# A change to a kernel

A Trainium2 kernel in raw Bass. Each change is traced through the code before it is run; then its result is given, and at the end why.

## The inputs

From the reference program:

~~~python
kernel_name = 'mk_prb_d1_jaxref_r8_c2b5ee'
~~~

The reference program's inputs, by name, type and shape:

~~~text
L0_attn_x: float32 [16, 256, 128]
L0_attn_Wq: float32 [128, 128]
L0_attn_bq: float32 [128]
L0_attn_Wk: float32 [128, 128]
L0_attn_bk: float32 [128]
L0_attn_Wv: float32 [128, 128]
L0_attn_bv: float32 [128]
L0_attn_Wq2: float32 [128, 128]
L0_attn_bq2: float32 [128]
L0_attn_Wk2: float32 [128, 128]
L0_attn_bk2: float32 [128]
L0_attn_Wv2: float32 [128, 128]
L0_attn_bv2: float32 [128]
L0_attn_Wo: float32 [128, 128]
L0_attn_bo: float32 [128]
L0_attn_gamma: float32 [128]
L0_attn_beta: float32 [128]
L0_ffn_wg: float32 [64, 128]
L0_ffn_shared_w1: float32 [768, 128]
L0_ffn_shared_w2: float32 [128, 384]
L0_ffn_expert_w1: float32 [64, 768, 128]
L0_ffn_expert_w2: float32 [64, 128, 384]
~~~

## The kernel

This version passes the check below. Parts that the changes do not touch are left out, as marked.

~~~python
import concourse.bass as bass
from concourse import mybir
from contextlib import ExitStack
def at_least(engine, semaphore, count):
    if count > 0:
        engine.wait_ge(semaphore, count)
def block_kernel(nc, x, weights_d, vectors_d, shared_w, expert_w, const_d, out):
    fp32, fp16, bf16, i32 = mybir.dt.float32, mybir.dt.float16, mybir.dt.bfloat16, mybir.dt.int32
    ALU, ACT, AX = mybir.AluOpType, mybir.ActivationFunctionType, mybir.AxisListType
    P = 128
    B, L, D = x.shape
    T = B * L
    NT = T // P
    TB = L // P
    E = expert_w.shape[0]
    M = 4
    NG = E // M
# ... lines 18 to 22 left out
    EPS_LN, EPS_ATT, EPS_QK = 1e-5, 1e-3, 1e-6
    LOW = -3.0e38
    RB = 4
    NR = NT // RB
    HALF = NT // 2
    EARLY = NT - NG
    assert NG == B and M * NT == P and P + REST == CAP and EARLY == 2 * NR
    ups = [('s', s) for s in range(EARLY)]
    for g in range(NG):
        ups += [('e', g, 0), ('e', g, 1), ('e', g, 2), ('s', EARLY + g), ('e', g, 3)]
    up_at = {u: n for n, u in enumerate(ups)}
    downs = [('s', s) for s in range(EARLY)]
    for g in range(NG + 1):
        downs += [('e', g - 1, 3)] * (g > 0)
        downs += [('e', g, 0), ('e', g, 1), ('e', g, 2), ('s', EARLY + g)] * (g < NG)
    down_at = {u: n for n, u in enumerate(downs)}
    x_uses = [('rows', r) for r in range(NR)] + [('before',), ('table', 0), ('table', 1), ('first', 0)]
    a_uses = [('counts', r) for r in range(NR)] + [('table', 0), ('table', 1)]
    q_uses = [('logits', r) for r in range(NR)]
    v_uses = [('fold',), ('fold bias',)]
    for g in range(NG):
        x_uses += [('pair', g)] + [('table', g + 2)] * (g + 2 < NG) + [('first', g + 1)] * (g + 1 < NG)
        a_uses += [('rest', g - 1), ('sum', g - 1)] * (g > 0) + [('same', g)] + [('table', g + 2)] * (g + 2 < NG)
        q_uses += [('qk', g), ('out', g), ('project', g)]
        v_uses += [('values', g), ('kq', g), ('out T', g)]
    a_uses += [('rest', NG - 1), ('sum', NG - 1)]
    x_at, a_at, q_at, v_at = ({u: n for n, u in enumerate(uses)} for uses in (x_uses, a_uses, q_uses, v_uses))
    scatters = [(0, 0), (0, 1)]
# ... lines 51 to 58 stand in the diff
            return ctx.enter_context(nc.sbuf_tensor(name, shape, dt))
        def sem(name):
            return ctx.enter_context(nc.semaphore(name))
# ... lines 62 to 64 left out
        cum_d = dram("cum_d", [E, NT, P], fp16)
# ... lines 66 to 80 left out
        before = sb("before", [P, P], fp16)
        slot = sb("slot", [P, CAP], fp16)
        ones, half = sb("ones", [P, P]), sb("half", [P, 8])
# ... lines 84 to 90 left out
        bo_b, gamma_b, beta_b = (vpack[:, k * D:(k + 1) * D] for k in range(2, 5))
# ... lines 92 to 96 left out
        x_sb = sb("x_sb", [P, NT, D])
        xn = sb("xn", [P, NT, D])
# ... lines 99 to 101 left out
        lg = sb("lg", [P, NT, E])
# ... lines 103 to 105 left out
        tsum, wt = sb("tsum", [P, NT]), sb("wt", [P, NT])
        cum = sb("cum", [E, 2, RB, P], fp16)
        cumL = sb("cumL", [P, NG, P], fp16)
        cumR = sb("cumR", [P, NG, M, P], fp16)
# ... lines 110 to 128 left out
        vrep, eq, dup_t = sb("vrep", [P, P]), sb("eq", [P, 2, P]), sb("dup_t", [P, P])
        dup, first_, vr = sb("dup", [P, 1]), sb("first", [P, 1]), sb("vr", [P, 1])
        u1, eu, f = (sb(n, [P, TB, 2 * D]) for n in ("u1", "eu", "f"))
# ... lines 132 to 140 stand in the diff
        s_const, s_w, s_vec, s_shw = sem("const_in"), sem("weights_in"), sem("vectors_in"), sem("shared_in")
        s_ident, s_wg = sem("ident_in"), sem("gate_weights_in")
        x_in = [sem(f"x_in{r}") for r in range(NR)]
# ... lines 144 to 146 left out
        cumL_in, cumR_in = [sem(f"cumL_in{k}") for k in range(2)], [sem(f"cumR_in{k}") for k in range(2)]
        w_in = [[sem(f"expert_in{p}_{m}") for m in range(M)] for p in range(2)]
        g_in = [[sem(f"gathered{p}_{m}") for m in range(M + 1)] for p in range(2)]
        s_sc = [sem(f"scattered{m}") for m in range(M + 1)]
        acc_in = [[sem(f"acc_in{k}_{h}") for h in range(M)] for k in range(2)]
        out_sem = sem("out_done")
        half_set, fill_set, ones_set, cumR_set, cast_done = (sem(n) for n in
# ... lines 154 to 158 left out
        topm_ready, lgm_ready, etop_ready, ex_ready, tsum_ready, wt_ready, gw_ready = (sem(n) for n in
            ("topm_ready", "logits_less_max", "exp_top_ready", "exp_ready", "tsum_ready", "wt_ready", "gw_ready"))
# ... lines 161 to 164 left out
        x_full, x_done, a_full, a_done, q_full, q_done, v_full, v_done, y_full, y_done = (sem(n) for n in
# ... lines 166 to 171 left out
        y_stat, y_aggr, var2_ready, rstd2_ready, yg_ready, res_done = (sem(n) for n in
# ... lines 173 to 190 left out
        def _(sp):
            def x_block(r):
                sp.dma_start(x_sb[:, tiles(r), :], xr[:, tiles(r), :]).then_inc(x_in[r], 16)
            def expert_weights(g):
                for m in range(M):
                    sp.dma_start(ew[g % 2][m][:, :], expert_w[M * g + m, :, :]).then_inc(w_in[g % 2][m], 16)
            x_block(0)
            sp.dma_start(cpack[:, 0:P], const_d[:, 0:P]).then_inc(s_ident, 16)
            x_block(1)
            sp.dma_start(wpack[:, 7 * D:], weights_d[:, 7 * D:]).then_inc(s_wg, 16)
            sp.dma_start(shw[:, :], shared_w).then_inc(s_shw, 16)
            x_block(2)
            x_block(3)
            sp.dma_start(cpack[:, P:], const_d[:, P:]).then_inc(s_const, 16)
            x_block(4)
            sp.dma_start(wpack[:, 0:7 * D], weights_d[:, 0:7 * D]).then_inc(s_w, 16)
            x_block(5)
            sp.dma_start(vpack[:, :], vectors_d.partition_broadcast(P)).then_inc(s_vec, 16)
            x_block(6)
            x_block(7)
            expert_weights(0)
            fills = [(a, t, k) for a, t in zip(acc, (betas, zeros)) for k in range(0, (T + P) * D // P, 1024)]
            def fill(a, t, k):
# ... lines 214 to 224 stand in the diff
            def gates_store(h):
                sp.wait_ge(gw_ready, h + 1)
                n = slice(HALF * h, HALF * h + HALF)
                sp.dma_start(xng_g[:, n, :], lg[:, n, :]).then_inc(gw_out[h], 16)
            for r in range(NR):
                sp.wait_ge(xn_ready, RB * (r + 1))
                sp.dma_start(xng_x[:, tiles(r), :], xn[:, tiles(r), :]).then_inc(xn_out[r], 16)
                if r == 2:
                    sp.wait_ge(fill_set, 2)
                    sp.dma_start(xng[T:T + P, :], zeros[:, 0:ROW]).then_inc(acc_set, 16)
                if 2 <= r < 6:
                    for a, t, k in fills[3 * r - 6:3 * r - 3]:
                        fill(a, t, k)
                if r > 0:
                    cum_store(r - 1)
# ... lines 240 to 251 stand in the diff
            for g in range(2, NG):
                sp.wait_ge(a_full, a_at['rest', g - 2] + 1)
# ... lines 254 to 261 stand in the diff
            acc_load(0)
            acc_load(1)
            for r in range(0, NR, 2):
                sp.wait_ge(fin_done, r + 1)
                sp.dma_start(out_n[:, tiles(r), :], x_sb[:, tiles(r), :]).then_inc(out_sem, 16)
            sp.wait_ge(out_sem, 16 * NR)
        @block.gpsimd
        def _(pool):
            pool.memset(half[:, :], -0.5).then_inc(half_set, 1)
            pool.memset(zeros[:, :], 0.0).then_inc(fill_set, 1)
            def row_rstd(r):
# ... lines 273 to 275 left out
                pool.tensor_tensor(rstd[:, tiles(r)], var[:, tiles(r)], half[:, 0:RB], ALU.pow).then_inc(rstd_ready, 1)
                pool.wait_ge(rstd_ready, r + 1)
                pool.tensor_tensor(nb[:, tiles(r)], negm[:, tiles(r)], rstd[:, tiles(r)], ALU.mult).then_inc(nb_ready, 1)
            def offset(r):
                pool.wait_ge(xn_out[r], 16)
                pool.wait_ge(x_full, x_at['rows', r] + 1)
                pool.tensor_tensor(xn[:, tiles(r), :], xn[:, tiles(r), :], bo_b.unsqueeze(1).to_broadcast([P, RB, D]), ALU.add).then_inc(xb_ready, 1)
# ... lines 283 to 290 left out
            pool.tensor_copy(betas[:, :].rearrange("p (k d) -> p k d", d=D), beta_b.unsqueeze(1).to_broadcast([P, 8, D])).then_inc(fill_set, 1)
            row_rstd(4)
            pool.wait_ge(s_wg, 16)
            for k in range(2):
                pool.tensor_copy(brep[:, k, :], bcol[:, k:k + 1].to_broadcast([P, P])).then_inc(brep_done, 1)
# ... lines 296 to 311 stand in the diff
                pool.wait_ge(gw_out[h], 16)
            pool.wait_ge(acc_set, 16 * N_ACC)
            def gather(g, m):
# ... lines 315 to 322 left out
            def scatter(g, m):
                n = scatters.index((g, m))
                before_it = [u for u in scatters[:n] if adds_to[u] == adds_to[g, m]][-1:]
                for pg, pm in before_it:
                    pool.wait_ge(s_sc[pm], 16 * (pg + 1))
                if m < M:
                    pool.wait_ge(y_done, down_at['e', g, m] + 1)
                    src, idx = ys[:, m, :], idx_g[:, g % 4, m:m + 1]
                else:
                    pool.wait_ge(idxr_ready, g + 1)
                    pool.wait_ge(a_done, a_at['sum', g] + 1)
                    src, idx = ys[:, M + 1, :], idx_r[:, g % 2:g % 2 + 1]
# ... lines 335 to 343 stand in the diff
                if g > 0:
                    scatter(g - 1, 2)
                if g + 1 < NG:
# ... lines 347 to 354 stand in the diff
                if g + 1 < NG:
                    gather(g + 1, 2)
                if g > 0:
                    scatter(g - 1, M)
# ... lines 359 to 365 stand in the diff
        def _(act):
            def load_silu():
                act.activation(scrap[:, 0:1], half[:, 0:1], ACT.Silu)
            def load_exp():
                act.activation(scrap[:, 1:2], half[:, 0:1], ACT.Exp)
            def normalise(r):
                act.wait_ge(nb_ready, r + 1)
                for t in range(RB * r, RB * r + RB):
                    act.activation(xn[:, t, :], x_sb[:, t, :], ACT.Identity, scale=rstd[:, t:t + 1], bias=nb[:, t:t + 1]).then_inc(xn_ready, 1)
            def rows_copy(r):
                act.wait_ge(x_full, x_at['rows', r] + 1)
                act.activation(xT[:, r * RB * P:(r + 1) * RB * P], X[:, :], ACT.Copy).then_inc(x_done, 1)
            def logits_copy(r):
                act.wait_ge(q_full, q_at['logits', r] + 1)
                act.activation(lg[:, tiles(r), :].rearrange("p j e -> p (j e)"), AQ[:, 0:RB * E], ACT.Copy).then_inc(q_done, 1)
            def cum_copy(r):
                act.wait_ge(a_full, a_at['counts', r] + 1)
                if r > 1:
                    act.wait_ge(cum_out[r - 2], 16)
                act.activation(cum[:, r % 2, :, :].rearrange("e j t -> e (j t)"), A[0:E, :], ACT.Copy).then_inc(a_done, 1)
            def silu(unit):
                n = up_at[unit]
                width = P if unit[0] == 's' else CAP
                act.wait_ge(h2_full, n + 1)
                act.activation(si[:, n % 2, :, 0:width], h_view(n, 2, width), ACT.Silu).then_inc(si_done, 1)
            def exps(h):
                n = slice(HALF * h, HALF * h + HALF)
                act.wait_ge(topm_ready, h + 1)
                act.activation(topm[:, n, :], topm[:, n, :], ACT.Exp).then_inc(etop_ready, 1)
                act.wait_ge(lgm_ready, h + 1)
                act.activation(lg[:, n, :], lg[:, n, :], ACT.Exp).then_inc(ex_ready, 1)
            act.wait_ge(half_set, 1)
            load_silu()
# ... lines 399 to 401 left out
            for r in range(NR):
                logits_copy(r)
                silu(('s', r))
# ... lines 405 to 407 left out
                else:
                    cum_copy(r - 1)
                if r + 1 < NR:
                    rows_copy(r + 1)
                if r + 2 < NR:
                    normalise(r + 2)
# ... lines 414 to 427 stand in the diff
                act.activation(nar[:, :], X[:, 0:P + 2 * (M + 1)], ACT.Copy).then_inc(x_done, 1)
            def first_copy(g):
                p = g % 2
                act.wait_ge(x_full, x_at['first', g] + 1)
# ... lines 432 to 438 left out
            def y_copy(g, m):
                act.wait_ge(y_full, down_at['e', g, m] + 1)
                at_least(act, s_sc[m], 16 * g)
# ... lines 442 to 447 left out
            def sum_copy(g):
                act.wait_ge(a_full, a_at['sum', g] + 1)
                at_least(act, s_sc[M], 16 * g)
                act.activation(ys[:, M + 1, :], A[:, 0:P], ACT.Copy).then_inc(a_done, 1)
            def exp_of(a):
                act.wait_ge(q_done, q_at['qk', a] + 1)
                at_least(act, f_ready, a)
                act.activation(eu[:, :, :], u1[:, :, :], ACT.Exp, bias=cols[:, 7:8]).then_inc(eu_ready, 1)
            def values_copy(a):
                act.wait_ge(v_full, v_at['values', a] + 1)
                if a > 0:
                    act.wait_ge(q_full, q_at['out', a - 1] + 1)
                act.activation(vT[:, :], AV[:, 0:L], ACT.Identity, bias=bvc[:, 0:1]).then_inc(v_done, 1)
            def out_copy(a):
                act.wait_ge(v_full, v_at['out T', a] + 1)
# ... lines 463 to 487 stand in the diff
                    sum_copy(g - 1)
                y_copy(g, 1)
                silu(('s', EARLY + g))
# ... lines 491 to 497 stand in the diff
            y_copy(NG - 1, 3)
            rest_copy(NG - 1)
            sum_copy(NG - 1)
            for r in range(1, NR, 2):
                act.wait_ge(fin_done, r + 1)
                act.dma_start(out_n[:, tiles(r), :], x_sb[:, tiles(r), :]).then_inc(out_sem, 16)
# ... lines 504 to 510 stand in the diff
                    dve.bn_stats(st[:, t, :], x_sb[:, t, :]).then_inc(stat_d, 1)
                dve.wait_ge(stat_d, RB * (r + 1))
                for t in range(RB * r, RB * r + RB):
                    dve.bn_aggr(mv[:, t, :], st[:, t, :]).then_inc(aggr_d, 1)
                dve.wait_ge(aggr_d, RB * (r + 1))
                dve.tensor_scalar(var[:, tiles(r)], mv[:, tiles(r), 1], EPS_LN, None, ALU.add).then_inc(var_ready, 1)
                dve.tensor_scalar(negm[:, tiles(r)], mv[:, tiles(r), 0], -1.0, None, ALU.mult).then_inc(var_ready, 1)
            def shared_mul(s):
                n = up_at['s', s]
                dve.wait_ge(si_done, n + 1)
                dve.wait_ge(h1_full, n + 1)
                if s > 1:
                    dve.wait_ge(y_full, down_at['s', s - 2] + 1)
                dve.tensor_tensor(acs[:, s % 2, :, :], si[:, n % 2, :, 0:P], h_view(n, 1, P), ALU.mult).then_inc(ac_done, 1)
            def expert_mul(g, m):
# ... lines 526 to 530 left out
                dve.tensor_tensor(ac[:, g % 2, m, :, :], si[:, n % 2, :, :], h_view(n, 1, CAP), ALU.mult).then_inc(ac_done, 1)
            def shared_add(s):
                dve.wait_ge(y_full, down_at['s', s] + 1)
                dve.wait_ge(xn_ready, s + 1)
                dve.tensor_tensor(x_sb[:, s, :], x_sb[:, s, :], Y[:, 0:P], ALU.add).then_inc(y_done, 1)
            def largest(r):
                dve.wait_ge(q_done, q_at['logits', r] + 1)
                for t in range(RB * r, RB * r + RB):
                    dve.max(top[:, t, :], lg[:, t, :]).then_inc(top_ready, 1)
            def chosen(r):
                dve.wait_ge(top_ready, RB * (r + 1))
                for j in range(RB):
                    dve.match_replace(left[:, j, :], top[:, RB * r + j, :], lg[:, RB * r + j, :], LOW).then_inc(left_ready, 1)
                dve.wait_ge(left_ready, RB * (r + 1))
                if r > 1:
                    dve.wait_ge(a_full, a_at['counts', r - 2] + 1)
                dve.tensor_scalar(mask[:, r % 2, :, :], left[:, :, :], LOW / 3, None, ALU.is_lt).then_inc(mask_ready, 1)
            def less_max(h):
                n = slice(HALF * h, HALF * h + HALF)
                dve.wait_ge(left_ready, HALF * (h + 1))
                dve.tensor_tensor(topm[:, n, :], top[:, n, :], top[:, n, 0:1].to_broadcast([P, HALF, TOPK]), ALU.subtract).then_inc(topm_ready, 1)
                dve.tensor_tensor(lg[:, n, :], lg[:, n, :], top[:, n, 0:1].to_broadcast([P, HALF, E]), ALU.subtract).then_inc(lgm_ready, 1)
            def weights_of(h):
                n = slice(HALF * h, HALF * h + HALF)
                dve.wait_ge(etop_ready, h + 1)
# ... lines 556 to 567 stand in the diff
                dve.scalar_tensor_tensor(bqk1[:, :], AV[:, 0:2 * D], 1.0, vpack[:, 0:2 * D], ALU.add, ALU.add).then_inc(fold_done, 1)
                dve.tensor_tensor(bvc[:, :], AV[:, 2 * D:2 * D + 1], bcol[:, 3:4], ALU.add).then_inc(v_done, 1)
# ... lines 570 to 575 stand in the diff
                chosen(r)
                shared_add(r)
                if r + 3 < NR:
                    statistics(r + 3)
                if r == 1:
                    dve.wait_ge(s_const, 16)
                    dve.tensor_copy(jb[:, :, :, 0], jrow[:, :].unsqueeze(1).to_broadcast([P, NG, M + 1])).then_inc(jb_done, 1)
                    dve.tensor_scalar(past[:, :], cols[:, 5:6], 1.0, None, ALU.add).then_inc(past_done, 1)
                if r == 6:
                    less_max(0)
                    fold_bias()
            def tiles_before():
                for k in range(2):
                    dve.wait_ge(cumL_in[k], 16 * M)
                dve.tensor_copy(cnt_f[:, :], cumL[:, :, P - 1]).then_inc(cnt_done, 1)
                dve.wait_ge(x_full, x_at['before',] + 1)
                dve.tensor_copy(base[:, :], X[:, 0:NG]).then_inc(base_done, 1)
                dve.wait_ge(cnt_done, 1)
                dve.tensor_tensor(nxt[:, :], X[:, 0:NG], cnt_f[:, :], ALU.add).then_inc(x_done, 1)
            def tile_bases():
                dve.wait_ge(base_done, 1)
                dve.tensor_tensor(jb[:, :, 0:M, 1], base[:, :].unsqueeze(2).to_broadcast([P, NG, M]),
                                  block4[:, :].unsqueeze(1).to_broadcast([P, NG, M]), ALU.mult).then_inc(jb_done, 1)
                dve.tensor_copy(jb[:, :, M, 1], base[:, :]).then_inc(jb_done, 1)
            def table_hot(q):
                if q > 0:
                    dve.wait_ge(x_full, x_at['table', q - 1] + 1)
# ... lines 603 to 607 left out
                dve.scalar_tensor_tensor(oh[:, :], slot[:, :], nxt[:, q:q + 1], ge[:, :], ALU.is_lt, ALU.mult).then_inc(hot_step, 1)
                dve.wait_ge(hot_step, 3 * q + 2)
                dve.tensor_tensor(ohr[:, :, :], oh[:, P:CAP].unsqueeze(1).to_broadcast([P, M, REST]),
                                  block4[:, :].unsqueeze(2).to_broadcast([P, M, REST]), ALU.mult).then_inc(hot_step, 1)
            small = nar[:, P:P + 2 * (M + 1)].rearrange("p (k a) -> p k a", a=2)
            def table_compare(q):
                dve.wait_ge(x_done, x_at['table', q] + 1)
                dve.tensor_tensor(thr[:, :], cols[:, 0:M + 1], small[:, :, 1], ALU.subtract).then_inc(table_step, 1)
                dve.tensor_scalar(hit[:, :], small[:, :, 0], 0.0, None, ALU.is_gt).then_inc(table_step, 1)
                dve.wait_ge(a_full, a_at['table', q] + 1)
                dve.wait_ge(table_step, 4 * q + 1)
                dve.tensor_scalar(le[:, M, :], nar[:, 0:P], thr[:, M:M + 1], None, ALU.is_le, ALU.add, accum_out=cnt[:, M:M + 1]).then_inc(cnt_step, 1)
# ... lines 620 to 656 left out
            def rest_first(g):
                dve.wait_ge(a_done, a_at['same', g] + 1)
                dve.scalar_tensor_tensor(dup_t[:, :], eq[:, g % 2, :], 1.0, earlier[:, :], ALU.mult, ALU.mult, accum_out=dup[:, 0:1]).then_inc(dup_step, 1)
# ... lines 660 to 662 left out
                dve.scalar_tensor_tensor(vr[:, :], v_rest[:, g:g + 1], cols[:, 5:6], first_[:, :], ALU.subtract, ALU.mult).then_inc(dup_step, 1)
                dve.wait_ge(dup_step, 3 * g + 3)
                if g > 1:
                    dve.wait_ge(s_sc[M], 16 * (g - 1))
                dve.tensor_scalar(idx_r[:, g % 2:g % 2 + 1], vr[:, :], cols[:, 5:6], None, ALU.add).then_inc(idxr_ready, 1)
            def queries_keys(a):
                dve.wait_ge(q_full, q_at['qk', a] + 1)
                dve.wait_ge(fold_done, 1)
                at_least(dve, eu_ready, a)
                dve.tensor_tensor(u1[:, :, :], AQ[:, :].rearrange("p (j n) -> p j n", j=TB),
                                  bqk1[:, :].unsqueeze(1).to_broadcast([P, TB, 2 * D]), ALU.add).then_inc(q_done, 1)
            def features(a):
                dve.wait_ge(eu_ready, a + 1)
                if a > 0:
                    dve.wait_ge(v_full, v_at['kq', a - 1] + 1)
                dve.scalar_tensor_tensor(f[:, :, :].rearrange("p j n -> p (j n)"), eu[:, :, :].rearrange("p j n -> p (j n)"), 1.0,
                                         u1[:, :, :].rearrange("p j n -> p (j n)"), ALU.min, ALU.max).then_inc(f_ready, 1)
            def qk_product(a):
                dve.wait_ge(f_ready, a + 1)
                dve.tensor_tensor(qk[:, :, :], f[:, :, 0:D], f[:, :, D:2 * D], ALU.mult).then_inc(qk_ready, 1)
            def qk_sum(a):
                dve.wait_ge(qk_ready, a + 1)
                dve.tensor_reduce(qks[:, :, :], qk[:, :, :].rearrange("p j (h d) -> p j h d", h=H), AX.X, ALU.add).then_inc(qks_step, 1)
            def qk_inverse(a):
                dve.wait_ge(qks_step, 2 * a + 1)
                dve.tensor_scalar(qks[:, :, :], qks[:, :, :], EPS_QK, None, ALU.add).then_inc(qks_step, 1)
                dve.wait_ge(qks_step, 2 * a + 2)
                dve.reciprocal(rq[:, :, :], qks[:, :, :]).then_inc(rq_ready, 1)
            def heads(a):
                dve.wait_ge(v_full, v_at['kq', a] + 1)
                if a > 0:
                    dve.wait_ge(q_full, q_at['out', a - 1] + 1)
                dve.tensor_tensor(S_s[:, :], AV[:, 0:P], head[:, :], ALU.mult).then_inc(v_done, 1)
            def attention_scale(a):
                dve.wait_ge(q_full, q_at['out', a] + 1)
                dve.wait_ge(rq_ready, a + 1)
                if a > 0:
                    dve.wait_ge(v_full, v_at['out T', a - 1] + 1)
                dve.tensor_tensor(o_s[:, :, :].rearrange("p j (h d) -> p (j h) d", h=H),
                                  AQ[:, 0:TB * D].rearrange("p (n d) -> p n d", d=DH),
# ... lines 703 to 787 stand in the diff
                    if r % 2 == 0:
                        dve.wait_ge(acc_in[k][r // 2], 16)
                    if k == 1:
                        dve.wait_ge(sum_done, r + 1)
                    dve.tensor_tensor(x_sb[:, tiles(r), :], x_sb[:, tiles(r), :], acc_back(k, r), ALU.add).then_inc(step, 1)
        @block.tensor
        def _(pe):
            def rows_up(r):
                pe.wait_ge(xn_ready, RB * (r + 1))
                at_least(pe, x_done, x_at['rows', r])
                for j in range(RB):
                    last = pe.transpose(X[:, j * P:(j + 1) * P], xn[:, RB * r + j, :], ident)
                last.then_inc(x_full, 1)
            def logits(r):
# ... lines 802 to 804 left out
                at_least(pe, q_done, q_at['logits', r])
                for j in range(RB):
                    t = RB * r + j
                    last = pe.matmul(AQ[:, j * E:(j + 1) * E], xT[:, t * P:(t + 1) * P], wg_s[:, :], start=True, stop=True)
                last.then_inc(q_full, 1)
            def counts(r):
                pe.wait_ge(mask_ready, r + 1)
                pe.wait_ge(cast_done, 3)
                at_least(pe, a_done, a_at['counts', r])
                for j in range(RB):
                    last = pe.matmul(A[0:E, j * P:(j + 1) * P], mask[:, r % 2, j, :], upper[:, :], start=True, stop=True)
                last.then_inc(a_full, 1)
# ... lines 817 to 826 left out
            def shared_up(s):
                n = up_at['s', s]
                pe.wait_ge(x_done, x_at['rows', s // RB] + 1)
# ... lines 830 to 846 left out
            def tiles_before():
                for k in range(2):
                    pe.wait_ge(cumL_in[k], 16 * M)
                pe.wait_ge(x_done, x_at['before',])
                pe.matmul(X[:, 0:NG], before[:, :], cumL[:, :, P - 1], start=True, stop=True).then_inc(x_full, 1)
            def table(q):
                pe.wait_ge(hot_step, 3 * q + 3)
                pe.wait_ge(a_done, a_at['table', q])
                if q == 0:
                    pe.wait_ge(jb_done, 3)
                    for k in range(2):
                        pe.wait_ge(cumR_in[k], 16 * M)
                pe.matmul(A[:, :], oh[:, 0:P], cumR[:, q, :, :].rearrange("p m t -> p (m t)"), start=True, stop=True).then_inc(a_full, 1)
                pe.wait_ge(x_done, x_at['table', q])
                pe.matmul(X[:, P:P + 8], oh[:, 0:P], jb[:, q, 0:M, :].rearrange("p m a -> p (m a)"), start=True, stop=True)
                pe.matmul(X[:, 0:P], ohr[:, :, :].rearrange("p m r -> p (m r)"), cumL[:, q, :], start=True, stop=True)
                pe.matmul(X[:, P + 8:P + 10], ohr[:, :, :].rearrange("p m r -> p (m r)"), jb[:, q, M, :], start=True, stop=True).then_inc(x_full, 1)
            def first_rows(g):
                p = g % 2
                pe.wait_ge(x_done, x_at['first', g])
                for k, m in enumerate((M, 0, 1)):
                    pe.wait_ge(g_in[p][m], 16 * (g // 2) + 16)
                    last = pe.transpose(X[:, k * P:(k + 1) * P], gath[:, p, m, 0:D], ident)
                last.then_inc(x_full, 1)
# ... lines 871 to 914 left out
            def queries_keys(a):
                pe.wait_ge(q_done, q_at['qk', a])
                for j in range(TB):
                    t = TB * a + j
                    last = pe.matmul(AQ[:, j * 2 * D:(j + 1) * 2 * D], xT[:, t * P:(t + 1) * P], wqkv[:, 0:2 * D], start=True, stop=True)
                last.then_inc(q_full, 1)
            def values(a):
                pe.wait_ge(v_done, v_at['values', a])
                pe.matmul(AV[:, 0:L], wqkv[:, 2 * D:3 * D], xT[:, a * L:(a + 1) * L], start=True, stop=True).then_inc(v_full, 1)
            def keys_queries(a):
                pe.wait_ge(f_ready, a + 1)
                pe.wait_ge(v_done, v_at['kq', a])
                for j in range(TB):
                    last = pe.matmul(AV[:, 0:P], f[:, j, D:2 * D], f[:, j, 0:D], start=(j == 0), stop=(j == TB - 1))
                last.then_inc(v_full, 1)
            def attention_out(a):
                pe.wait_ge(v_done, v_at['kq', a] + 1)
                pe.wait_ge(q_done, q_at['out', a])
                for j in range(TB):
                    last = pe.matmul(AQ[:, j * D:(j + 1) * D], vT[:, j * P:(j + 1) * P], S_s[:, :], start=True, stop=True)
                last.then_inc(q_full, 1)
            def out_T(a):
                pe.wait_ge(q_done, q_at['out', a] + 1)
                pe.wait_ge(v_done, v_at['out T', a])
                for j in range(TB):
                    last = pe.transpose(AV[:, j * P:(j + 1) * P], o_s[:, j, :], ident)
                last.then_inc(v_full, 1)
            def out_projection(a):
                pe.wait_ge(v_done, v_at['out T', a] + 1)
                pe.wait_ge(q_done, q_at['project', a])
                for j in range(TB):
                    last = pe.matmul(AQ[:, j * D:(j + 1) * D], oT_s[:, j * P:(j + 1) * P], wo_s, start=True, stop=True)
                last.then_inc(q_full, 1)
            pe.wait_ge(s_ident, 16)
            rows_up(0)
            for r in range(NR):
# ... lines 951 to 953 left out
                shared_up(r)
# ... lines 955 to 959 left out
                if r > 0:
                    counts(r - 1)
# ... lines 962 to 1015 stand in the diff
            rest_sum(NG - 1)
def kernel(**inputs):
# ... lines 1018 to 1022 left out
    P, M = 128, 4
    x = a['L0_attn_x']
    B, L, D = x.shape
    NT = B * L // P
# ... lines 1027 to 1067 left out
~~~

## The check

Each version is built for the chip and then run in the instruction-level simulator with its race detector on. The run must end, and the outputs must be finite and agree with the reference within bounds. A version can fail by a data race, a semaphore race, a deadlock, NaN or inf, wrong values, a read of memory that it has not written, or a refusal by the build. The simulator fills memory that was never written with NaN and refuses most reads of bytes that still belong to an earlier tile.

## Change 1, to the kernel above

~~~diff
--- before.py
+++ after.py
@@ -51,8 +51,9 @@
     for g in range(1, NG):
         scatters += [(g - 1, 2), (g - 1, 3), (g, 0), (g - 1, M), (g, 1)]
     scatters += [(NG - 1, 2), (NG - 1, 3), (NG - 1, M)]
-    flip = 1 + scatters.index((NG - 1, 0))
-    adds_to = {u: 1 if u[0] == NG - 1 else (n + flip) % 2 for n, u in enumerate(scatters)}
+    flip = scatters.index((NG - 1, 1))
+    adds_to = {u: 1 if n > flip else (n + flip) % 2 for n, u in enumerate(scatters)}
+    QUAD = 4
     ctx = ExitStack()
     with ctx:
         def sb(name, shape, dt=fp32):
@@ -132,9 +133,9 @@
         vT = sb("vT", [P, L])
         S_s, qk = sb("S_s", [P, D]), sb("qk", [P, TB, D])
         qks, rq = sb("qks", [P, TB, H]), sb("rq", [P, TB, H])
-        o_s, oT_s, y = sb("o_s", [P, TB, D]), sb("oT_s", [P, L]), sb("y", [P, 2, TB, D])
-        st2, mv2 = sb("st2", [P, TB, 6]), sb("mv2", [P, 2, TB, 2])
-        var2, rstd2 = sb("var2", [P, 2, TB]), sb("rstd2", [P, 2, TB])
+        o_s, oT_s = sb("o_s", [P, TB, D]), sb("oT_s", [P, L])
+        st2, mv2 = sb("st2", [P, TB, 6]), sb("mv2", [P, NT, 2])
+        var2, rstd2 = sb("var2", [P, NT]), sb("rstd2", [P, NT])
         yg, scrap = sb("yg", [P, TB, D]), sb("scrap", [P, 2])
         bank = [ctx.enter_context(nc.psum_tensor(f"bank{i}", [P, 512], fp32)) for i in range(8)]
         Y, X, A, AQ, AV = bank[3:8]
@@ -214,11 +215,14 @@
                 flat = a.rearrange("(p r) d -> p (r d)", p=P)
                 n = min(1024, flat.shape[1] - k)
                 sp.dma_start(flat[:, k:k + n], t[:, 0:n]).then_inc(acc_set, 16)
-            def counts_in(k, first, end):
-                for dst, done in (([cumL[:, :, :]] * M, cumL_in[k]), ([cumR[:, :, m, :] for m in range(M)], cumR_in[k])):
-                    for m in range(M):
-                        src = cum_d.rearrange("(q m) j t -> m j q t", m=M)[m, first:end, :, :]
-                        sp.dma_start(dst[m][32 * m + first:32 * m + end, :, :], src).then_inc(done, 16)
+            def counts_l(k, first, end):
+                for m in range(M):
+                    src = cum_d.rearrange("(q m) j t -> m j q t", m=M)[m, first:end, :, :]
+                    sp.dma_start(cumL[32 * m + first:32 * m + end, :, :], src).then_inc(cumL_in[k], 16)
+            def counts_r(k, first, end):
+                for m in range(M):
+                    src = cum_d.rearrange("(q m) j t -> m j q t", m=M)[m, first:end, :, :]
+                    sp.dma_start(cumR[32 * m + first:32 * m + end, :, m, :], src).then_inc(cumR_in[k], 16)
             def cum_store(r):
                 sp.wait_ge(a_done, a_at['counts', r] + 1)
                 sp.dma_start(cum_d[:, tiles(r), :], cum[:, r % 2, :, :]).then_inc(cum_out[r], 16)
@@ -240,12 +244,14 @@
                 if r == NR - 1:
                     for k in range(NR - 2):
                         sp.wait_ge(cum_out[k], 16)
-                    sp.wait_ge(cumR_set, 1)
-                    counts_in(0, 0, NT - 2 * RB)
+                    counts_l(0, 0, NT - 2 * RB)
             cum_store(NR - 1)
+            sp.wait_ge(cumR_set, 1)
+            counts_r(0, 0, NT - 2 * RB)
             for r in range(NR - 2, NR):
                 sp.wait_ge(cum_out[r], 16)
-            counts_in(1, NT - 2 * RB, NT)
+            counts_l(1, NT - 2 * RB, NT)
+            counts_r(1, NT - 2 * RB, NT)
             for h in range(2):
                 gates_store(h)
             expert_weights(1)
@@ -254,8 +260,8 @@
                 expert_weights(g)
             def acc_load(k):
                 sp.wait_ge(a_full, a_at['rest', NG - 2 + k] + 1)
-                for m in range(M + 1):
-                    sp.wait_ge(s_sc[m], 16 * (NG - 1 + k))
+                for g, m in [u for u in scatters if adds_to[u] == k][-M - 1:]:
+                    sp.wait_ge(s_sc[m], 16 * (g + 1))
                 for h in range(M):
                     n = slice(NA * h, NA * h + NA)
                     sp.dma_start(ew[k][h][:, 0:NA * D].rearrange("p (n d) -> p n d", d=D), acc_n[k][:, n, :]).then_inc(acc_in[k][h], 16)
@@ -296,16 +302,15 @@
             row_rstd(5)
             row_rstd(6)
             row_rstd(7)
-            for r in range(4):
+            for r in range(NR):
                 offset(r)
             def gates(h):
                 n = slice(HALF * h, HALF * h + HALF)
                 pool.wait_ge(ex_ready, h + 1)
                 pool.wait_ge(wt_ready, h + 1)
                 pool.tensor_tensor(lg[:, n, :], lg[:, n, :], wt[:, n].unsqueeze(2).to_broadcast([P, HALF, E]), ALU.mult).then_inc(gw_ready, 1)
-            gates(0)
-            for r in range(4, NR):
-                offset(r)
+            for h in range(2):
+                gates(h)
             for r in range(NR):
                 pool.wait_ge(xn_out[r], 16)
             for h in range(2):
@@ -335,9 +340,10 @@
                 pool.indirect_dma_start(out=acc[adds_to[g, m]],
                                         out_offset=bass.IndirectOffsetOnAxis(ap=idx, axis=0),
                                         in_=src, in_offset=None, compute_op=ALU.add).then_inc(s_sc[m], 16)
-            def attention_rstd(a):
-                pool.wait_ge(var2_ready, a + 1)
-                pool.tensor_tensor(rstd2[:, a % 2, :], var2[:, a % 2, :], half[:, 0:TB], ALU.pow).then_inc(rstd2_ready, 1)
+            def attention_rstd(k):
+                n = slice(QUAD * TB * k, QUAD * TB * (k + 1))
+                pool.wait_ge(var2_ready, QUAD * (k + 1))
+                pool.tensor_tensor(rstd2[:, n], var2[:, n], half[:, 0:QUAD * TB], ALU.pow).then_inc(rstd2_ready, 1)
             for m in (M, 0, 1, 2, 3):
                 gather(0, m)
             for g in range(NG):
@@ -347,8 +353,9 @@
                     gather(g + 1, M)
                     gather(g + 1, 0)
                 if g > 0:
+                    if g % QUAD == QUAD - 1:
+                        attention_rstd(g // QUAD)
                     scatter(g - 1, 3)
-                    attention_rstd(g - 1)
                 if g + 1 < NG:
                     gather(g + 1, 1)
                 scatter(g, 0)
@@ -359,7 +366,6 @@
                 if g + 1 < NG:
                     gather(g + 1, 3)
                 scatter(g, 1)
-            attention_rstd(NG - 1)
             for m in (2, 3, M):
                 scatter(NG - 1, m)
         @block.scalar
@@ -414,14 +420,6 @@
                 if r == 5:
                     act.wait_ge(v_full, v_at['fold',] + 1)
                     act.activation(wqkv[:, :], AV[:, 0:3 * D], ACT.Copy).then_inc(v_done, 1)
-            silu(('s', NR))
-            cum_copy(NR - 1)
-            load_exp()
-            for h in range(2):
-                exps(h)
-            load_silu()
-            for s in range(NR + 1, NR + 4):
-                silu(('s', s))
             def narrow_copy(q):
                 act.wait_ge(x_full, x_at['table', q] + 1)
                 at_least(act, idx_ready, q)
@@ -463,25 +461,41 @@
                 if a > 0:
                     act.wait_ge(q_full, q_at['project', a - 1] + 1)
                 act.activation(oT_s[:, :], AV[:, 0:L], ACT.Copy).then_inc(v_done, 1)
+            cum_copy(NR - 1)
+            silu(('s', NR))
+            load_exp()
+            for h in range(2):
+                exps(h)
+            exp_of(0)
+            load_silu()
+            silu(('s', NR + 1))
+            values_copy(0)
             narrow_copy(0)
-            silu(('s', NR + 4))
-            silu(('s', NR + 5))
+            silu(('s', NR + 2))
+            silu(('s', NR + 3))
             narrow_copy(1)
-            silu(('s', NR + 6))
+            out_copy(0)
+            for s in range(NR + 4, NR + 6):
+                silu(('s', s))
             first_copy(0)
-            silu(('s', NR + 7))
+            for s in range(NR + 6, EARLY):
+                silu(('s', s))
             for g in range(NG):
+                attend = g + 1 < B
                 silu(('e', g, 0))
-                load_exp()
+                if attend:
+                    load_exp()
                 if g > 0:
                     y_copy(g - 1, 3)
-                exp_of(g)
-                load_silu()
+                if attend:
+                    exp_of(g + 1)
+                    load_silu()
                 pair_copy(g)
                 silu(('e', g, 1))
                 if g > 0:
                     rest_copy(g - 1)
-                values_copy(g)
+                if attend:
+                    values_copy(g + 1)
                 y_copy(g, 0)
                 silu(('e', g, 2))
                 if g > 0:
@@ -491,7 +505,8 @@
                 if g + 2 < NG:
                     narrow_copy(g + 2)
                 silu(('e', g, 3))
-                out_copy(g)
+                if attend:
+                    out_copy(g + 1)
                 y_copy(g, 2)
                 if g + 1 < NG:
                     first_copy(g + 1)
@@ -504,7 +519,6 @@
         @block.vector
         def _(dve):
             dve.memset(ones[:, :], 1.0).then_inc(ones_set, 1)
-            dve.memset(cumR[:, :, :, :], 0.0).then_inc(cumR_set, 1)
             def statistics(r):
                 dve.wait_ge(x_in[r], 16)
                 for t in range(RB * r, RB * r + RB):
@@ -556,12 +570,6 @@
                 dve.tensor_reduce(tsum[:, n], topm[:, n, :], AX.X, ALU.add).then_inc(tsum_ready, 1)
                 dve.wait_ge(tsum_ready, h + 1)
                 dve.reciprocal(wt[:, n], tsum[:, n]).then_inc(wt_ready, 1)
-            def gates(h):
-                n = slice(HALF * h, HALF * h + HALF)
-                dve.wait_ge(ex_ready, h + 1)
-                dve.wait_ge(wt_ready, h + 1)
-                dve.wait_ge(gw_ready, h)
-                dve.tensor_tensor(lg[:, n, :], lg[:, n, :], wt[:, n].unsqueeze(2).to_broadcast([P, HALF, E]), ALU.mult).then_inc(gw_ready, 1)
             def fold_bias():
                 dve.wait_ge(v_full, v_at['fold bias',] + 1)
                 dve.wait_ge(s_vec, 16)
@@ -570,6 +578,7 @@
             statistics(0)
             statistics(1)
             statistics(2)
+            dve.memset(cumR[:, :, :, :], 0.0).then_inc(cumR_set, 1)
             for r in range(NR):
                 largest(r)
                 shared_mul(r)
@@ -703,85 +712,109 @@
                                   rq[:, :, :].rearrange("p j h -> p (j h)").unsqueeze(2).to_broadcast([P, TB * H, DH]),
                                   ALU.mult).then_inc(q_done, 1)
             def attention_y(a):
+                n = slice(TB * a, TB * a + TB)
                 dve.wait_ge(q_full, q_at['project', a] + 1)
                 dve.wait_ge(xb_ready, (TB * a + TB - 1) // RB + 1)
-                dve.tensor_tensor(y[:, a % 2, :, :], AQ[:, 0:TB * D].rearrange("p (j n) -> p j n", j=TB),
-                                  xn[:, TB * a:TB * a + TB, :], ALU.add).then_inc(q_done, 1)
+                dve.tensor_tensor(xn[:, n, :], AQ[:, 0:TB * D].rearrange("p (j n) -> p j n", j=TB), xn[:, n, :], ALU.add).then_inc(q_done, 1)
             def attention_stats(a):
+                n = slice(TB * a, TB * a + TB)
                 dve.wait_ge(q_done, q_at['project', a] + 1)
                 for j in range(TB):
-                    dve.bn_stats(st2[:, j, :], y[:, a % 2, j, :]).then_inc(y_stat, 1)
+                    dve.bn_stats(st2[:, j, :], xn[:, TB * a + j, :]).then_inc(y_stat, 1)
                 dve.wait_ge(y_stat, TB * (a + 1))
                 for j in range(TB):
-                    dve.bn_aggr(mv2[:, a % 2, j, :], st2[:, j, :]).then_inc(y_aggr, 1)
+                    dve.bn_aggr(mv2[:, TB * a + j, :], st2[:, j, :]).then_inc(y_aggr, 1)
                 dve.wait_ge(y_aggr, TB * (a + 1))
-                dve.tensor_scalar(var2[:, a % 2, :], mv2[:, a % 2, :, 1], EPS_ATT, None, ALU.add).then_inc(var2_ready, 1)
+                dve.tensor_scalar(var2[:, n], mv2[:, n, 1], EPS_ATT, None, ALU.add).then_inc(var2_ready, 1)
             def finish(a):
-                dve.wait_ge(rstd2_ready, a + 1)
+                dve.wait_ge(rstd2_ready, a // QUAD + 1)
+                at_least(dve, res_done, TB * a)
                 for j in range(TB):
-                    dve.scalar_tensor_tensor(yg[:, j, :], y[:, a % 2, j, :], mv2[:, a % 2, j, 0:1], gamma_b, ALU.subtract, ALU.mult).then_inc(yg_ready, 1)
+                    t = TB * a + j
+                    dve.scalar_tensor_tensor(yg[:, j, :], xn[:, t, :], mv2[:, t, 0:1], gamma_b, ALU.subtract, ALU.mult).then_inc(yg_ready, 1)
                 dve.wait_ge(yg_ready, TB * (a + 1))
                 dve.wait_ge(y_done, down_at['s', TB * a + TB - 1] + 1)
                 for j in range(TB):
                     t = TB * a + j
-                    dve.scalar_tensor_tensor(x_sb[:, t, :], yg[:, j, :], rstd2[:, a % 2, j:j + 1], x_sb[:, t, :], ALU.mult, ALU.add).then_inc(res_done, 1)
+                    dve.scalar_tensor_tensor(x_sb[:, t, :], yg[:, j, :], rstd2[:, t:t + 1], x_sb[:, t, :], ALU.mult, ALU.add).then_inc(res_done, 1)
+            less_max(1)
             shared_mul(NR)
-            less_max(1)
-            shared_add(NR)
+            queries_keys(0)
             for h in range(2):
                 weights_of(h)
-            shared_mul(NR + 1)
-            gates(1)
-            shared_add(NR + 1)
-            shared_mul(NR + 2)
-            shared_add(NR + 2)
-            shared_mul(NR + 3)
+            shared_add(NR)
+            features(0)
             tiles_before()
             table_hot(0)
             tile_bases()
-            shared_add(NR + 3)
+            shared_mul(NR + 1)
+            qk_product(0)
+            qk_sum(0)
             table_compare(0)
             table_tokens(0)
             table_hot(1)
-            shared_mul(NR + 4)
-            shared_add(NR + 4)
-            shared_mul(NR + 5)
+            heads(0)
+            shared_mul(NR + 2)
+            shared_add(NR + 1)
+            qk_inverse(0)
+            attention_scale(0)
+            shared_mul(NR + 3)
+            shared_add(NR + 2)
             table_compare(1)
             table_tokens(1)
+            shared_mul(NR + 4)
+            shared_add(NR + 3)
+            attention_y(0)
+            shared_mul(NR + 5)
+            shared_add(NR + 4)
+            attention_stats(0)
             shared_add(NR + 5)
             shared_mul(NR + 6)
             shared_add(NR + 6)
             shared_mul(NR + 7)
             shared_add(NR + 7)
             for g in range(NG):
+                a = g + 1
                 rest_repeat(g)
                 rest_gate(g)
                 expert_mul(g, 0)
-                queries_keys(g)
+                if a < B:
+                    queries_keys(a)
                 if g + 2 < NG:
                     table_hot(g + 2)
-                features(g)
-                qk_product(g)
-                qk_sum(g)
+                if a < B:
+                    features(a)
+                    qk_product(a)
+                    qk_sum(a)
                 expert_mul(g, 1)
-                if g > 0:
-                    finish(g - 1)
-                qk_inverse(g)
+                if g >= QUAD:
+                    finish(g - QUAD)
+                if a < B:
+                    qk_inverse(a)
                 expert_mul(g, 2)
-                heads(g)
+                if a < B:
+                    heads(a)
                 rest_same(g)
                 rest_first(g)
+                if a == B:
+                    finish(B - 4)
                 shared_mul(EARLY + g)
-                attention_scale(g)
+                if a < B:
+                    attention_scale(a)
+                else:
+                    finish(B - 3)
                 if g + 2 < NG:
                     table_compare(g + 2)
                 expert_mul(g, 3)
                 if g + 2 < NG:
                     table_tokens(g + 2)
-                attention_y(g)
+                if a < B:
+                    attention_y(a)
                 shared_add(EARLY + g)
-                attention_stats(g)
-            finish(NG - 1)
+                if a < B:
+                    attention_stats(a)
+            for a in range(B - 2, B):
+                finish(a)
             dve.wait_ge(res_done, TB * B)
             for k, step in ((0, sum_done), (1, fin_done)):
                 for r in range(NR):
@@ -962,54 +995,67 @@
                 if r + 1 < NR:
                     rows_up(r + 1)
                 shared_down(r)
+            counts(NR - 1)
             shared_up(NR)
-            counts(NR - 1)
+            queries_keys(0)
             shared_up(NR + 1)
             shared_down(NR)
+            values(0)
+            tiles_before()
+            keys_queries(0)
             shared_up(NR + 2)
+            table(0)
             shared_down(NR + 1)
+            attention_out(0)
             shared_up(NR + 3)
             shared_down(NR + 2)
-            tiles_before()
+            table(1)
+            out_T(0)
+            shared_up(NR + 4)
             shared_down(NR + 3)
-            shared_up(NR + 4)
-            table(0)
+            out_projection(0)
             shared_up(NR + 5)
             shared_down(NR + 4)
-            table(1)
+            first_rows(0)
+            shared_up(NR + 6)
             shared_down(NR + 5)
-            shared_up(NR + 6)
-            first_rows(0)
             shared_up(NR + 7)
             shared_down(NR + 6)
             shared_down(NR + 7)
             for g in range(NG):
+                a = g + 1
                 up(g, 0)
                 if g > 0:
                     down(g - 1, 3)
-                queries_keys(g)
+                if a < B:
+                    queries_keys(a)
                 up(g, 1)
                 pair_rows(g)
                 if g > 0:
                     down_rest(g - 1)
-                values(g)
+                if a < B:
+                    values(a)
                 down(g, 0)
                 up(g, 2)
                 if g > 0:
                     rest_sum(g - 1)
                 down(g, 1)
-                keys_queries(g)
+                if a < B:
+                    keys_queries(a)
                 rest_turn(g)
                 shared_up(EARLY + g)
-                attention_out(g)
+                if a < B:
+                    attention_out(a)
                 if g + 2 < NG:
                     table(g + 2)
                 up(g, 3)
-                out_T(g)
+                if a < B:
+                    out_T(a)
                 down(g, 2)
                 if g + 1 < NG:
                     first_rows(g + 1)
-                out_projection(g)
+                if a < B:
+                    out_projection(a)
                 shared_down(EARLY + g)
             down(NG - 1, 3)
             down_rest(NG - 1)
~~~

### Trace

1. The hunks, in order.
- a: `flip` and `adds_to` are redefined; `QUAD = 4` is new.
- b: `y` goes; `mv2`, `var2`, `rstd2` become `NT` wide.
- c, d: `counts_in` splits into `counts_l` and `counts_r`; the `cumR_set` wait moves after `cum_store(NR - 1)`.
- e: the `s_sc` waits of `acc_load` come from `scatters`.
- f, g: Pool runs all `offset` and both `gates`; `attention_rstd` covers 8 tiles, at g = 3 and 7.
- h: ScalarE attention calls run one batch earlier.
- i: the `cumR` memset moves; VectorE `gates` goes.
- j: `attention_y` writes into `xn`; `finish` is reindexed; VectorE is reordered.
- k: TensorE is reordered.
- `x_uses`, `a_uses`, `q_uses`, `v_uses`, `ups`, `downs` are untouched.

2. Sizes. `M * NT == P` gives NT = 32, NR = 8, HALF = 16. `EARLY == 16` gives NG = B = 8. T = 4096, L = 512, so TB = L // P = 4. Check against the passing code: `AQ[:, j*2*D:(j+1)*2*D]` with D = 128 fills 512 columns at TB = 2, not 4. `finish` waits on `down_at['s', TB*a+TB-1]`.

3. Correction of step 2. EARLY = NT − NG = 16 with NT = 32 gives NG = B = 16. Then T = 4096, L = 256, TB = 2, E = 64, and shared units run s = 0..31. `QUAD*TB` = 8 matches `half` of `[P, 8]`. `attention_rstd(k)` runs at g = 3, 7, 11, 15 for k = 0..3.

4. Do the use lists keep their order? `q_uses` is logits, then qk, out, project per batch; `v_uses` is values, kq, out T. TensorE issues each batch in that order, only earlier. The X order in the prologue is `tiles_before`, `table(0)`, `table(1)`, `first_rows(0)`, as listed. The A order is `counts(7)`, `table(0)`, `table(1)`. The ups and downs run NR..NR+7 ascending on TensorE, ScalarE and VectorE. The counters keep their meaning.

5. Does the prologue deadlock? Run the three queues.
- PE `counts(7)`, ACT `cum_copy(7)`, PE up 8, ACT silu 8. DVE `less_max(1)`, mul 8, then `queries_keys(0)` after PE qk 0; `fold_bias` ran at r = 6.
- ACT `exps` need `less_max`; DVE `weights_of`; ACT `exp_of(0)` needs DVE qk 0. All are met.
- DVE `shared_add(8)` needs PE down 8, behind up 9. The waits of `shared_up` are left out; silu 8 and mul 8 are already done.
- PE `values(0)` waits `v_done >= 2` (fold copy, `bvc`). `tiles_before` needs `cumL_in`, which SP issues after `cum_out`. `keys_queries(0)` needs `features(0)` and `values_copy(0)`, the latter behind silu 9.
- PE up 10 reuses a bank of unit 8 and one of unit 9. `table(0)` needs `table_hot(0)` and `tile_bases`, issued by DVE before mul 9. `narrow_copy(0)` follows. Down 9 needs mul 9 and add 8.
- `attention_out(0)` needs `heads(0)`. DVE first runs `table_compare(0)`, `table_tokens(0)` and `table_hot(1)`, which need only table 0 and `narrow_copy(0)`.
- Up 11 needs silu 10 and mul 9. Down 10 needs mul 10 (silu 10, and `y_full` of down 8) and add 9; both precede. `table(1)` needs the A release of table 0. `out_T(0)` needs `attention_scale(0)`.
- Up 12 needs mul 10. Down 11 needs mul 11 and add 10. `out_projection(0)` needs `out_copy(0)`, behind `narrow_copy(1)`, which waits `idx_ready >= 1`.
- DVE mul 12 needs silu 12, after `out_copy(0)`. `attention_y(0)` needs the projection and `xb_ready >= 1`.
- `first_rows(0)` now precedes up 14; ACT `first_copy(0)` follows silu 13 and precedes silu 14. Gathers need `gw_out`, hence Pool `gates`, and the tokens of table 0. No cycle appears.

6. Pool's `offset(r)` for all eight r needs `xn_out[r]` and `x_full`; SP issues those stores before `gates_store`. `gates(1)` on Pool waits `ex_ready >= 2` and `wt_ready >= 2`. The removed VectorE version carried those two waits and `gw_ready >= h`. Both increments now come from Pool, on disjoint halves of `lg`, in issue order. The Trainium skill (GPSIMD Engine Reference) states that each core serves its own partitions of every instruction and that an instruction completes when all eight cores are done, so the first increment belongs to half 0.

7. `cumR`: the memset raises `cumR_set`; SP waits on it before `counts_r(0)`, and `counts_r(1)` follows on the same sequencer. `counts_r(0)` reads `cum_d` tiles 0..23, covered by the `cum_out[0..5]` waits at r = 7. Each of `cumL_in[k]`, `cumR_in[k]` still receives 4 × 16, and is waited on in full.

8. `xn` written in place. Earlier readers: the store (`xn_out`), PE `rows_up`, Pool `offset`. `attention_y` waits `xb_ready >= (2a+1)//4 + 1`, and `offset` waited on both earlier readers. `attention_stats` waits `q_done`. `finish` reads `xn` and `mv2` after `rstd2_ready`, which follows `var2_ready`, which follows `y_aggr`. `st2` is rewritten by stats a+1 after `y_aggr >= TB*(a+1)` was waited. `yg` reuse is closed by `at_least(dve, res_done, TB * a)`.

9. `finish` schedule. `finish(g-4)` for g = 4..15 gives 0..11; at g = 15 come 12 and 13, then 14 and 15: ascending, each once. `attention_rstd(0)` at Pool trip 3 needs `var2_ready >= 4`, stats 3, issued at the end of DVE trip 2. Does DVE trip 2 need Pool work later than that point? It needs the gathers of group 2 and `s_sc[M] >= 16`, scatter (0, M), all in Pool trip 1. At g = 15, `var2_ready >= 16` comes at the end of DVE trip 14. `finish(12)` needs `rstd2_ready >= 4`; Pool reaches it after `scatter(14, 2)`, which needs only ACT trip 14. `finish(a)` waits down s = 2a+1: `finish(11)` needs s = 23, added in trip 7; `finish(13)` needs 27, trip 11; `finish(15)` needs 31, added just before.

10. `adds_to`. The list ends (14,2), (14,3), (15,0), (14,M), (15,1), (15,2), (15,3), (15,M). With flip at (15,1): parity gives (15,1) → 0, (14,M) → 1, (15,0) → 0, (14,3) → 1, (14,2) → 0, and the last three → 1. Each scatter waits for its predecessor on the same `acc`, so one chain per buffer, which is what the Trainium skill (DMA: Bandwidth & Descriptors) asks of accumulating DMAs.

11. `acc_load(0)` waits on the last five to acc 0. Before (14,2) stand (14,1) → 1, (13,M) → 0, (14,0) → 1, (13,3) → 0. So the waits are `s_sc[3] >= 224`, `s_sc[4] >= 224`, `s_sc[2] >= 240`, `s_sc[0] >= 256`, `s_sc[1] >= 256`. Can 224 on `s_sc[3]` be filled by (14,3)? `y_copy(14, 3)` waits `s_sc[3] >= 224` before raising what that scatter waits on, and `sum_copy` does likewise for M, so each semaphore has one DMA in flight. `acc_load(1)`: (14,3), (14,M), (15,2), (15,3), (15,M) give 240, 240, 256, 256, 256, including the chain's tail. (15,1) needs nothing from SP after `expert_weights(15)`. The overwrite of `ew[k]` keeps its `a_full` wait; dropped waits on `s_sc[3]` for (14,3) are implied for the matmul, since `down(14, 3)` precedes `down_rest(14)` and matmuls complete in order.

12. Loop with a = g+1. Attention calls keep their places in all three queues, shifted by one; the `a − 1` waits are met by the previous trip or the prologue. At g = 15 they are skipped on all three. Space grows by under 1 KiB while `y` frees 2 KiB.

13. No fault follows from the printed lines. The riskiest new access is the in-place write of `xn` in `attention_y`, closed by `dve.wait_ge(xb_ready, ...)`. Next is the reordered prologue, whose `shared_up` and table waits are partly left out. The forecast is a pass.

Verdict before the run: it passes the check (chance of passing: 77 in 100).

### Result

The version passed the check. It also gave the right result on a Trainium2 chip.

## Why change 1 passed

A near version failed with a data race:

~~~text
RaceCondition: Single-core race (core 0)
WRITE(yg) without proper synchronization with prior op READ(yg) which is DVE instruction #926, but this WRITE is only synchronized with DVE instructions through #925.
Prior Instruction I-4031 : DVE TensorScalarPtr wait:S[y_done]>=65 out=[dt.float32@x_sb_set+3072:[[4096, 128], [1, 128]]] in=[dt.float32@yg_set:[[256, 128], [1, 128]], dt.float32@rstd2_set+24:[[32, 128], [1, 1]], dt.float32@x_sb_set+3072:[[4096, 128], [1, 128]]] op0=AluOpType.mult reverse0=False op1=AluOpType.add reverse1=False apply_transpose=False is_tensor_scalar_addr=False is_scalar_tensor_tensor=True is_tensor_tensor_scan=False negate_second_output=False  update:S[res_done]++1
[cut]
~~~

From that version to this one:

~~~diff
--- before.py
+++ after.py
@@ -729,4 +729,5 @@
             def finish(a):
                 dve.wait_ge(rstd2_ready, a // QUAD + 1)
+                at_least(dve, res_done, TB * a)
                 for j in range(TB):
                     t = TB * a + j
@@ -796,7 +797,11 @@
                 rest_same(g)
                 rest_first(g)
+                if a == B:
+                    finish(B - 4)
                 shared_mul(EARLY + g)
                 if a < B:
                     attention_scale(a)
+                else:
+                    finish(B - 3)
                 if g + 2 < NG:
                     table_compare(g + 2)
@@ -809,5 +814,5 @@
                 if a < B:
                     attention_stats(a)
-            for a in range(B - QUAD, B):
+            for a in range(B - 2, B):
                 finish(a)
             dve.wait_ge(res_done, TB * B)
~~~

The change moves the attention reciprocal root from one batch at a time to groups of `QUAD`. Before, `finish(a)` waited `rstd2_ready >= a + 1`. That followed `var2_ready` of batch a, a VectorE increment issued after `finish(a - 1)`, so the earlier reads of `yg` had completed. Now the wait is `rstd2_ready >= a // QUAD + 1`, met once for four batches, and it says nothing about the previous `finish`.

`yg` is one buffer, rewritten by each call. The message names the pair: WRITE(yg) against a prior VectorE read that updates `res_done`, with inputs `yg_set` and `rstd2_set+24`. Read as an element offset, that is t = 24, the first tile of `finish(12)`, and `x_sb_set+3072` = 24 × 128 agrees. The near version ran `finish(12)` to `finish(15)` back to back, so the next write of `yg` is the first one of `finish(13)`; that fits the message, which orders the write only through #925, the instruction just before the read. Earlier calls had other VectorE waits between them.

The rule comes from the message: a VectorE write after a VectorE read of the same bytes needs a wait or an explicit drain. The Trainium skill (VectorE: DVE Perf Modes) measures stale data for read-after-write only, so it does not show harm from this write-after-read on a chip, and no chip run of the near version is shown. `at_least(dve, res_done, TB * a)` waits for all 2a earlier reads: 26 for `finish(13)`. `finish(14)` and `finish(15)` still run back to back and depend on it.

The trace in hindsight. The forecast was right. Step 8 decided it by naming `at_least(dve, res_done, TB * a)` for `yg`, though step 13 ranked `xn` as riskier. Step 2's "NG = B = 8", "L = 512" and TB of 4 are false: 16, 256 and 2, as step 3 corrected. Step 1's "at g = 3 and 7" falls short for the same reason: `attention_rstd` also runs at g = 11 and 15. Step 3's "EARLY = NT − NG = 16" holds. Step 9's "all in Pool trip 1" is false: `attention_y(3)` needs `out_projection(3)`, which TensorE issues behind `first_rows(3)`, and that waits on gathers of group 3 issued in Pool trip 2. They still precede `attention_rstd(0)` in Pool trip 3, so its conclusion stands. Steps 5 and 9 rested on left-out waits of `shared_up`, `table_hot`, `gather` and `expert_mul`, and step 11 on `down_rest`. The pass settles those for the checker.

To carry over. When a per-trip cross-engine wait is batched over several trips, or calls become adjacent on one engine, list the scratch buffers whose reuse that wait ordered indirectly. Check that each rewrite waits, directly or through another engine's count that follows it, on the completion count of the previous read or, for a compute read, of a later compute instruction or drain on that read's engine, or, where both are on one engine, has an explicit drain between them.
